# Start-up rescheduling of the weight split, the second batch's transposes and copies, and the first group's vector work

A Trainium2 kernel in raw Bass, reviewed for correctness before it was run.

## The reference

~~~python
import numpy as np
import jax
import jax.numpy as jnp
def _softmax(x, axis=-1):
    return jax.nn.softmax(x, axis=axis)
def _gelu(x):
    return jax.nn.gelu(x, approximate=True)
def _silu(x):
    return jax.nn.silu(x)
def _sigmoid(x):
    return jax.nn.sigmoid(x)
def _layernorm(x, axis=-1, eps=1e-05):
    m = jnp.mean(x, axis=axis, keepdims=True)
    v = jnp.var(x, axis=axis, keepdims=True)
    return (x - m) / jnp.sqrt(v + eps)
def _scatter_add(tgt, idx, src, axis=0):
    return tgt.at[idx].add(src)
def _segment_sum(src, seg, n):
    return jax.ops.segment_sum(src, seg, n)
kernel_name = 'mk_cond_resid_d2_seqx_r4_969e3c'
def setup_inputs(seed: int=0):
    np.random.seed(seed)
    _w = jnp.asarray
    def _rec_inputs():
        import jax
        import jax.numpy as jnp
        _rk = jax.random.key(seed)
        x = -0.0005207 + 1.001 * jax.random.normal(jax.random.fold_in(_rk, 1), (2, 1024, 256), jnp.float32)
        _lenS = 1024 - jax.random.randint(jax.random.fold_in(_rk, 7), (2,), 0, max(1, 1024 // 4) + 1, jnp.int32)
        _lenS2 = 1024 - jax.random.randint(jax.random.fold_in(_rk, 8), (2,), 0, max(1, 1024 // 4) + 1, jnp.int32)
        fside_Bx8_0 = jax.random.uniform(jax.random.fold_in(_rk, 11), (2, 8), jnp.float32, 0.0, 0.556406)
        condB_sharedgateprob = jax.random.uniform(jax.random.fold_in(_rk, 12), (2,), jnp.float32, 0.0, 0.794948)
        itok_B_0_2 = jax.random.randint(jax.random.fold_in(_rk, 13), (2,), 0, 3, jnp.int32)
        return (x, fside_Bx8_0, condB_sharedgateprob, itok_B_0_2)
    x, fside_Bx8_0, condB_sharedgateprob, itok_B_0_2 = _rec_inputs()
    def _L0_cond_setup():
        import jax, jax.numpy as jnp
        import numpy as np
        E, B, S, D, F = (8, 2, 256, 256, 1024)
        key = jax.random.key(seed)
        ks = jax.random.split(key, 9)
        sc_d = 1.0 / np.sqrt(D)
        sc_f = 1.0 / np.sqrt(F)
        hidden_states = jax.random.normal(ks[0], (B, S, D), dtype=jnp.float32)
        gating_probs = jax.nn.softmax(jax.random.normal(ks[1], (B, E), dtype=jnp.float32), axis=-1)
        shared_gate_prob = jax.nn.sigmoid(jax.random.normal(ks[2], (B, 1), dtype=jnp.float32))
        Wg = jax.random.normal(ks[3], (E, D, F), dtype=jnp.float32) * sc_d
        Wu = jax.random.normal(ks[4], (E, D, F), dtype=jnp.float32) * sc_d
        Wd = jax.random.normal(ks[5], (E, F, D), dtype=jnp.float32) * sc_f
        Sg = jax.random.normal(ks[6], (D, F), dtype=jnp.float32) * sc_d
        Su = jax.random.normal(ks[7], (D, F), dtype=jnp.float32) * sc_d
        Sd = jax.random.normal(ks[8], (F, D), dtype=jnp.float32) * sc_f
        return {'hidden_states': hidden_states, 'gating_probs': gating_probs, 'shared_gate_prob': shared_gate_prob, 'Wg': Wg, 'Wu': Wu, 'Wd': Wd, 'Sg': Sg, 'Su': Su, 'Sd': Sd}
    _L0_cond_all = _L0_cond_setup()
    _L0_cond_in = {k: v for k, v in _L0_cond_all.items() if k in ('Wg', 'Wu', 'Wd', 'Sg', 'Su', 'Sd')}
    del _L0_cond_all
    def _L1_cond_setup():
        import jax, jax.numpy as jnp
        import numpy as np
        NEG_INF = -1e+30
        key = jax.random.key(seed)
        k1, k2, k3, k4, k5 = jax.random.split(key, 5)
        B, S, D, A = (16, 256, 256, 64)
        hidden = jax.random.normal(k1, (B, S, D), dtype=jnp.float32)
        W1 = jax.random.normal(k2, (D, A), dtype=jnp.float32) / np.sqrt(D)
        b1 = jax.random.normal(k3, (A,), dtype=jnp.float32) * 0.01
        v = jax.random.normal(k4, (A,), dtype=jnp.float32) / np.sqrt(A)
        prompt_type_ids = jax.random.randint(k5, (B,), 0, 3, dtype=jnp.int32)
        return {'hidden': hidden, 'W1': W1, 'b1': b1, 'v': v, 'prompt_type_ids': prompt_type_ids}
    _L1_cond_all = _L1_cond_setup()
    _L1_cond_in = {k: v for k, v in _L1_cond_all.items() if k in ('W1', 'b1', 'v')}
    del _L1_cond_all
    return {'x': x, 'fside_Bx8_0': fside_Bx8_0, 'condB_sharedgateprob': condB_sharedgateprob, 'itok_B_0_2': itok_B_0_2, 'L0_cond_Wg': _L0_cond_in['Wg'], 'L0_cond_Wu': _L0_cond_in['Wu'], 'L0_cond_Wd': _L0_cond_in['Wd'], 'L0_cond_Sg': _L0_cond_in['Sg'], 'L0_cond_Su': _L0_cond_in['Su'], 'L0_cond_Sd': _L0_cond_in['Sd'], 'L1_cond_W1': _L1_cond_in['W1'], 'L1_cond_b1': _L1_cond_in['b1'], 'L1_cond_v': _L1_cond_in['v']}
def reference(x, fside_Bx8_0, condB_sharedgateprob, itok_B_0_2, L0_cond_Wg, L0_cond_Wu, L0_cond_Wd, L0_cond_Sg, L0_cond_Su, L0_cond_Sd, L1_cond_W1, L1_cond_b1, L1_cond_v):
    import jax
    import jax.numpy as jnp
    def _L0_cond_ref(hidden_states, gating_probs, shared_gate_prob, Wg, Wu, Wd, Sg, Su, Sd):
        import jax, jax.numpy as jnp
        import numpy as np
        E, B, S, D, F = (8, 2, 256, 256, 1024)
        h = hidden_states
        g = jnp.einsum('bsd,edf->ebsf', h, Wg)
        u = jnp.einsum('bsd,edf->ebsf', h, Wu)
        expert_outs = jnp.einsum('ebsf,efd->ebsd', jax.nn.silu(g) * u, Wd)
        expert_output = jnp.einsum('be,ebsd->bsd', gating_probs, expert_outs)
        shared = jnp.einsum('bsf,fd->bsd', jax.nn.silu(h @ Sg) * (h @ Su), Sd)
        sg = shared_gate_prob[:, :, None]
        return (1.0 - sg) * expert_output + sg * shared
    def _L1_cond_ref(hidden, W1, b1, v, prompt_type_ids):
        import jax, jax.numpy as jnp
        import numpy as np
        NEG_INF = -1e+30
        B, S, D = hidden.shape
        attn_in = jnp.tanh(jnp.einsum('bsd,da->bsa', hidden, W1) + b1)
        scores = jnp.einsum('bsa,a->bs', attn_in, v)
        idx = jnp.arange(S)
        j = idx[:, None]
        l = idx[None, :]
        prefix_m = l <= j
        postfix_m = l >= j
        cloze_m = l != j
        pt = prompt_type_ids[:, None, None]
        mask = jnp.where(pt == 0, prefix_m[None], jnp.where(pt == 1, postfix_m[None], cloze_m[None]))
        masked_scores = jnp.where(mask, scores[:, None, :], NEG_INF)
        p = jax.nn.softmax(masked_scores, axis=-1)
        cnt = jnp.sum(mask, axis=-1).astype(hidden.dtype)
        pooled = jnp.einsum('bjl,bld->bjd', p, hidden) / cnt[..., None]
        return pooled
    x = x + _L0_cond_ref(x, fside_Bx8_0, condB_sharedgateprob[:, None], L0_cond_Wg, L0_cond_Wu, L0_cond_Wd, L0_cond_Sg, L0_cond_Su, L0_cond_Sd)
    x = x + _L1_cond_ref(x, L1_cond_W1, L1_cond_b1, L1_cond_v, itok_B_0_2)
    return x
_drawn_inputs = setup_inputs
def setup_inputs(seed=0):
    import zlib
    import numpy as np
    out = dict(_drawn_inputs(seed))
    spreads = {}
    factors = {'L1_cond_W1': 19.605, 'L1_cond_b1': 64.0, 'L1_cond_v': 38.561}
    for name, (base, spread) in spreads.items():
        noise = np.random.default_rng([zlib.crc32(name.encode()), seed]).standard_normal(out[name].shape)
        drawn = base * np.exp(spread * noise) if base else spread * noise
        out[name] = jnp.asarray(drawn.astype(out[name].dtype))
    for name, factor in factors.items():
        out[name] = (out[name] * factor).astype(out[name].dtype)
    return out
~~~

## The kernel before

This version passed the check below.

Parts that the change does not touch are left out, as marked.

~~~python
from contextlib import ExitStack
from math import prod
import concourse.bass as bass
from concourse import mybir
F32 = mybir.dt.float32
F32R = mybir.dt.float32r
I32 = mybir.dt.int32
ALU = mybir.AluOpType
ACT = mybir.ActivationFunctionType
AX_X = mybir.AxisListType.X
P = 128
BANK = 512
NEG_INF = -1e30
XQ = {1: 0, 2: 1, 7: 2, 6: 3, 4: 4, 5: 5, 3: 6}
WQ = {1: 0, 2: 1, 3: 2, 5: 3, 7: 4, 6: 5, 4: 6}
NP = 7
def cond_resid_kernel(nc, x, fside, shared_gate, prompt_type, Wg, Wu, Wd, Sg, Su, Sd, W1, b1, v, out):
    B, S, D = x.shape
    E, _, F = Wg.shape
    A = W1.shape[1]
    KD = D // P
    NT = S // BANK
    NJ = S // P
    NEXP = E + 1
    FT = F // P
    CHUNK = 4
    FIRST = 8
    LAST = 12
    PAIR = 2
    LAG = 2
    HB = LAG + 1
    RING = 6
    RAWS = 2
    JB = BANK // D
    NB = NJ // JB
    PIECE = 2
    XA = D + 2
    LANES = (0, 32, 64)
    LANE = 32
# ... lines 40 to 52 left out
    NU, NG = len(uses), len(groups)
# ... lines 54 to 68 left out
    with ExitStack() as ctx:
# ... lines 70 to 77 left out
        def bank(name):
            return ctx.enter_context(nc.psum_tensor(name, [P, BANK], F32))
        def sem(name):
            return ctx.enter_context(nc.semaphore(name))
# ... lines 82 to 264 left out
        HEAD = 2
        BLOCKS = ("blkmax", "diag", "before", "after")
        JOINS = ("bias", "max1", "max2")
        CARRIED = ("carg", "earg", "cmax")
        EDIAG = tuple(f"ediag{at}" for at in LANES)
        MAXIMA = ("neg", "negr", "negl", "neg0", "neg1")
# ... lines 271 to 276 left out
        COL = e_ps[:, 0:NJ]
        ROW = [ps[:, 0:P] for ps in (g_ps, acc[0][NT - 1])]
        BLK = [ps[:, 0:NJ] for ps in (e_ps, acc[1][NT - 1])]
        MAXB = [[e_ps, e_ps], [acc[d][NT - 1] for d in range(KD)]]
        SUM = [ps[:, 0:XA] for ps in (v_ps[0], g_ps)]
        POOLED = [v_ps[1], *(acc[d][0] for d in range(KD)), v_ps[0]]
        def weights(n):
            hi, lo = (wq_hi, wq_lo) if n % RING < RING // 2 else (wq_hi2, wq_lo2)
            return hi[:, n % RING % (RING // 2)], lo[:, n % RING % (RING // 2)]
        CONST_STEPS = 2 * NT + 2 + 4 + 2 + 1 + 3 + 1 + 1 + 1 + 1 + 6 + 3 + 3 + B * (2 + 4 + 6 + 3)
        SQ = {5: 0, 7: 1, 6: 2, 3: 3}
        BLOCK = {1: (0, 0), 2: (0, 1), 4: (1, 1)}
        ROUNDED = ((1, 2, 4, 7, 6, 5, 3), (1, 2, 7, 6, 4, 5, 3))
        COPIED = (1, 4, 2)
# ... lines 291 to 312 left out
        def load_d(queue, m):
            e, f = uses[m * PAIR]
            d = Wd[e] if e < E else Sd
            queue.dma_start(raw_d[:, m % RAWS, :, :],
                            d[f * P:(f + PAIR) * P, :].rearrange("(j p) d -> p j d", p=P)).then_inc(staged_d[m % RAWS], 16)
        def load_x(queue, b, i):
            queue.dma_start(x_nat[:, b, i * PIECE:(i + 1) * PIECE, :], x_dram[b, i]).then_inc(x_loaded[b][i], 16)
        @block.sync
        def _(sp):
# ... lines 322 to 340 left out
            for m in range(RAWS, NU // PAIR):
                sp.wait_ge(gu_split, (m - RAWS + 1) * PAIR)
                load_gu(sp, m)
                sp.wait_ge(d_split, (m - RAWS + 1) * PAIR)
                load_d(sp, m)
            for b in range(B):
# ... lines 347 to 351 left out
        def _(pool):
            steps = [0]
            t_steps = [0]
            def const(ins):
                steps[0] += 1
                ins.then_inc(const_step, 1)
                pool.wait_ge(const_step, steps[0])
            def t_made(ins):
                t_steps[0] += 1
                ins.then_inc(t_step, 1)
                pool.wait_ge(t_step, t_steps[0])
            nc.gpsimd.memset(zero[:], 0.0).then_inc(ones_ready, 1)
            nc.gpsimd.memset(ones[:], 1.0).then_inc(ones_ready, 1)
            pool.wait_ge(ones_ready, 2)
            nc.gpsimd.affine_select(out=ident[:], in_=ones[:], compare_op=ALU.is_equal, fill=0.0, base=0,
                                    pattern=[[1, P]], channel_multiplier=-1).then_inc(ident_ready, 1)
            def split(src, hi, lo, n, hi_done, hi_count, lo_done):
                nc.gpsimd.tensor_tensor(hi, src, zero[:, 0:1].unsqueeze(2).broadcast_to([P, n, P]),
                                        ALU.add).then_inc(hi_done, 1)
                pool.wait_ge(hi_done, hi_count)
                nc.gpsimd.tensor_tensor(lo, src, hi.bitcast(F32), ALU.subtract).then_inc(lo_done, 1)
            def combine(s, cols):
                w = raw[:, s, :, cols]
# ... lines 375 to 379 left out
            def split_d(n):
                s, j = n // PAIR % RAWS, n % PAIR
                if j == 0:
                    pool.wait_ge(staged_d[s], (n // PAIR // RAWS + 1) * 16)
                if n >= RING:
                    pool.wait_ge(down_done[1], final_group[n - RING] + 1)
                nc.gpsimd.tensor_tensor(wd_hi[:, n % RING, :], raw_d[:, s, j, :], zero[:, 0:1].broadcast_to([P, D]),
                                        ALU.add).then_inc(d_hi_done, 1)
                pool.wait_ge(d_hi_done, n + 1)
                nc.gpsimd.tensor_tensor(wd_lo[:, n % RING, :], raw_d[:, s, j, :], wd_hi[:, n % RING, :].bitcast(F32),
                                        ALU.subtract).then_inc(d_split, 1)
            def combine_pair(m):
                s = m % RAWS
                if m:
                    pool.wait_ge(staged_g[s], (m // RAWS + 1) * 16)
                    pool.wait_ge(staged_u[s], (m // RAWS + 1) * 16)
                    combine(s, slice(0, PAIR * P))
                    return
                hi, lo = weights(0)
                w = raw[:, s, :, 0:P]
                pool.wait_ge(first_g, 16)
                split(w[:, 1:3, :], hi[:, 0:2, :], lo[:, 0:2, :], 2, gu0_hi_done, 1, gu0_split)
                pool.wait_ge(first_u, 16)
                combine(s, slice(0, P))
                split(w[:, 3:8, :], hi[:, 2:NP, :], lo[:, 2:NP, :], NP - 2, gu_hi_done, 1, gu_split)
                pool.wait_ge(staged_g[s], 16)
                pool.wait_ge(staged_u[s], 16)
                combine(s, slice(P, PAIR * P))
            def constants():
# ... lines 409 to 429 left out
            def flags():
                pool.wait_ge(l1_loaded, (2 + 2 * NT) * 16)
                const(nc.gpsimd.tensor_copy(ptype[:], ptype_i[:]))
                const(nc.gpsimd.tensor_scalar(is_pre[:], ptype[:], 0.0, None, ALU.is_equal))
# ... lines 434 to 437 left out
                for flag, w in ((f_before, w_before), (f_after, w_after), (f_self, w_self)):
                    const(nc.gpsimd.tensor_scalar(flag[:], w[:], 1.0, -NEG_INF, ALU.subtract, ALU.mult))
                const(nc.gpsimd.tensor_tensor(cnt_slope[:], w_before[:], w_after[:], ALU.subtract))
                const(nc.gpsimd.tensor_scalar(cnt_rest[:], w_after[:], float(S - 1), None, ALU.mult))
                const(nc.gpsimd.tensor_tensor(cnt_rest[:], cnt_rest[:], w_self[:], ALU.add))
            def masks(b):
# ... lines 444 to 452 left out
                    const(nc.gpsimd.tensor_scalar(blk_part[:], other_way[:], w_after[:, one], None, ALU.mult))
                    const(nc.gpsimd.tensor_tensor(m[:, b, :], m[:, b, :], blk_part[:], ALU.add))
                for m in (mask[:, b, :], blk_mask[:, b, :], blk_mask_to[:, b, :]):
                    const(nc.gpsimd.tensor_scalar(m, m, 1.0, -NEG_INF, ALU.subtract, ALU.mult))
            def make_gates():
                pool.wait_ge(gates_loaded, 2 * 16)
                nc.gpsimd.tensor_scalar(sg_rest[:], sg[:], -1.0, 1.0, ALU.mult, ALU.add).then_inc(gate_step, 1)
                nc.gpsimd.tensor_copy(gates[:, :, E:NEXP], sg[:].unsqueeze(2)).then_inc(gate_step, 1)
                pool.wait_ge(gate_step, 2)
                nc.gpsimd.tensor_tensor(gates[:, :, 0:E], probs[:], sg_rest[:].unsqueeze(2).broadcast_to([P, B, E]),
                                        ALU.mult).then_inc(gate_step, 1)
            EXTRA = {13: constants, 17: flags, 21: lambda: masks(0), 25: lambda: masks(1)}
            combine_pair(0)
            for n in range(NU):
                if n in EXTRA:
                    EXTRA[n]()
                if n % PAIR == 0 and n + PAIR < NU:
                    combine_pair(n // PAIR + 1)
                if n == 0:
                    make_gates()
                split_d(n)
            assert steps[0] == CONST_STEPS
            for b in range(B):
                pool.wait_ge(p_done[3], end_of_b[b] + 1)
                nc.gpsimd.memset(x1[b][:, :, D:XA], 1.0).then_inc(x1_ones, 1)
                nc.gpsimd.memset(e_diag[b][:], 0.0).then_inc(diag_zeroed, 1)
        @block.scalar
        def _(act):
            load_x(act, 0, 1)
            load_w(act, 0, Wg, (0,), slice(1, 3), first_g)
            load_w(act, 0, Wu, (0,), slice(0, 4, 3), first_u)
            act.wait_ge(ones_ready, 2)
            nc.scalar.activation(warm[:], zero[:], ACT.Silu).then_inc(warm_done, 1)
            def copy_xT(b, *blocks):
                for t, k in blocks:
                    act.wait_ge(xT_done, (b * NT + t) * KD + k + 1)
                    nc.scalar.activation(xT[:, b, k, t * BANK:(t + 1) * BANK], acc[k][t][:],
                                         ACT.Copy).then_inc(xT_copied, 1)
            def round_x(b, q):
                if q in SQ:
                    act.wait_ge(s_done[b], SQ[q] + 1)
                elif b == 0:
                    act.wait_ge(xT_done, BLOCK[q][0] * KD + BLOCK[q][1] + 1)
                nc.scalar.activation(xs_hi[b][:, XQ[q], :], x_source(b, q), ACT.Copy).then_inc(xs_hi_done[b], 1)
            def round_w(n):
                act.wait_ge(t_step, 3 * (n // PAIR + 2 if n >= PAIR else n + 1))
                if n >= RING:
                    act.wait_ge(p_done[3], final_group[n - RING] + 1)
                elif n >= RING // 2:
                    act.wait_ge(xT_done, B * KD * NT)
                s, j = n // PAIR % RAWS, n % PAIR
                part = slice(2 if n == 1 else 0, NP)
                nc.scalar.activation(weights(n)[0][:, part, :], raw[:, s, 1 + part.start:8, j * P:(j + 1) * P],
                                     ACT.Copy).then_inc(gu_hi_done, 1)
            def seed(i):
                act.wait_ge(p_done[1], i + 1)
                if i >= 2:
                    act.wait_ge(h_split[0], i - 1)
                elif i == 1:
                    act.wait_ge(xs_split[0], XQ[5] + 1)
                nc.scalar.activation(v_ps[i % 2][:], g_ps[:], ACT.Copy).then_inc(seeded, 1)
# ... lines 514 to 567 left out
            def exp_carry(b, blocks):
                act.wait_ge(dve_l1, DVE_L1["bias", b])
                for j in blocks:
                    n, at = j * P // BANK, slice(j * P % BANK, j * P % BANK + P)
                    src = carry[b][:, j * P:(j + 1) * P]
                    if b == 0:
                        act.wait_ge(max_copied, n + 1)
                    else:
                        act.wait_ge(dve_l1, DVE_L1[f"parg{n}", b])
                        src = MAXB[b][n][:, at]
# ... lines 578 to 590 left out
            def first_bank(k):
                if k == 0:
                    tanh(0)
                elif k == 1:
                    copy_col(0)
                elif k == 2:
                    copy_x1(0, 0)
                elif k == 4:
                    copy_x1(0, 3)
                elif k in (5, 6):
                    copy_max(k - 5)
            def second_bank(k):
                if k == 1:
                    copy_row(0)
                elif k in (2, 3):
                    copy_x1(0, k - 1)
            round_x(0, 1)
            round_x(0, 2)
            act.wait_ge(xs_split[0], 1)
            copy_xT(0, BLOCK[1])
            copy_xT(0, BLOCK[4])
            act.wait_ge(xs_split[0], 2)
            copy_xT(0, BLOCK[2])
            seed(0)
            round_x(0, 4)
            round_x(0, 7)
            act.wait_ge(staged_g[0], 16)
            nc.scalar.activation(weights(1)[0][:, 0:2, :], raw[:, 0, 1:3, P:PAIR * P], ACT.Copy).then_inc(gu1_hi_done, 1)
            gate_first(0)
            round_x(0, 6)
            act.wait_ge(s_done[0], SQ[6] + 1)
            round_x(0, 5)
            keep_p7(0)
            round_x(0, 3)
            keep_v(0)
            round_w(1)
            ROUND_X1 = {3: (1, 2), 4: (7, 6), 5: (4, 5), 6: (3,)}
            for i in range(NG):
                if i + 1 < NG:
                    seed(i + 1)
                gate_second(i)
                first_bank(i - L1_AT)
                if i == 0:
                    round_w(2)
                if i + 1 < NG:
                    gate_first(i + 1)
                round_h(1, i)
                if i + 1 < NG:
                    keep_p7(i + 1)
                round_h(0, i)
                if i + 1 < NG:
                    keep_v(i + 1)
                second_bank(i - L1_AT)
                if i < NT:
                    copy_xT(1, (i, 0), (i, 1))
                if i in round_at:
                    round_w(round_at[i])
                for q in ROUND_X1.get(i, ()):
                    round_x(1, q)
            exp_blocks(0)
            exp_carry(0, range(NJ))
            for n in range(NT):
                round_carry(0, n)
            exp_probs(0, range(NJ))
            tanh(1)
            copy_col(1)
            copy_row(1)
            copy_sum(0)
            copy_x1(1, 0, 1)
            exp_blocks(1)
            copy_x1(1, 2, 3)
            for n in range(NT):
                blocks = range(n * BANK // P, (n + 1) * BANK // P)
                exp_probs(1, blocks)
                if n:
                    copy_sum(1)
                exp_carry(1, blocks)
                round_carry(1, n)
        @block.vector
        def _(dve):
# ... lines 671 to 673 left out
            def combine_x(b, q):
                a11, a12, a21, a22 = (half_of(b, t, k) for t in range(NT) for k in range(KD))
                if b:
                    dve.wait_ge(xs_split[0], NP)
                dst = sum_of(b, q)
                if q == 5:
                    ins = nc.vector.scalar_tensor_tensor(out=dst, in0=a21 if b else acc[0][1][:], scalar=-1.0, in1=a22,
                                                         op0=ALU.mult, op1=ALU.subtract)
                elif q == 7:
                    ins = nc.vector.tensor_tensor(dst, a11, a21 if b else acc[0][1][:], ALU.subtract)
                elif q == 6:
                    dve.wait_ge(s_done[b], SQ[5] + 1)
                    ins = nc.vector.scalar_tensor_tensor(out=dst, in0=sum_of(b, 5), scalar=-1.0, in1=a11,
                                                         op0=ALU.mult, op1=ALU.subtract)
                else:
                    dve.wait_ge(s_done[b], SQ[6] + 1)
                    ins = nc.vector.tensor_tensor(dst, a12, sum_of(b, 6), ALU.subtract)
                ins.then_inc(s_done[b], 1)
            def rest_x(b, q):
                dve.wait_ge(xs_hi_done[b], ROUNDED[b].index(q) + 1)
                if b == 0 and q == 4:
                    dve.wait_ge(xT_copied, COPIED.index(q) + 1)
                nc.vector.tensor_tensor(xs_lo[b][:, XQ[q], :], x_source(b, q),
                                        xs_hi[b][:, XQ[q], :].bitcast(F32), ALU.subtract).then_inc(xs_split[b], 1)
            def rest_w(n):
                dve.wait_ge(gu_hi_done, n + 1)
                hi, lo = weights(n)
                s, j = n // PAIR % RAWS, n % PAIR
                part = slice(2 if n == 1 else 0, NP)
                nc.vector.tensor_tensor(lo[:, part, :], raw[:, s, 1 + part.start:8, j * P:(j + 1) * P],
                                        hi[:, part, :].bitcast(F32), ALU.subtract).then_inc(gu_split, 1)
            rest_x(0, 1)
            rest_x(0, 2)
            dve.wait_ge(xT_done, KD + 1)
            nc.vector.tensor_copy(half_of(0, 1, 0), acc[0][1][:]).then_inc(xT_own, 1)
            dve.wait_ge(xT_copied, COPIED.index(4) + 1)
            combine_x(0, 5)
            dve.wait_ge(xT_own, 1)
            combine_x(0, 7)
            combine_x(0, 6)
            rest_x(0, 7)
            dve.wait_ge(xs_hi_done[0], ROUNDED[0].index(6) + 1)
            dve.wait_ge(xT_copied, COPIED.index(2) + 1)
            combine_x(0, 3)
            for q in (6, 4):
                rest_x(0, q)
            dve.wait_ge(gu1_hi_done, 1)
            nc.vector.tensor_tensor(weights(1)[1][:, 0:2, :], raw[:, 0, 1:3, P:PAIR * P],
                                    weights(1)[0][:, 0:2, :].bitcast(F32), ALU.subtract).then_inc(gu1_split, 1)
            rest_x(0, 5)
            rest_w(1)
            rest_x(0, 3)
            COMBINE_X1 = {2: (5, 7), 3: (6,), 4: (3,)}
            REST_X1 = {4: (1,), 5: (2, 7), 6: (6, 4), 7: (5, 3)}
            dve.wait_ge(gate_step, 3)
            def gate_of(i):
                b, n = groups[i][:2]
                e = uses[n][0]
                return gates[:, b, e:e + 1]
            def second_gate(i):
                dve.wait_ge(p_done[4], i + 1)
                dve.wait_ge(v_copied, i + 1)
                if i:
                    dve.wait_ge(silu1_done, i)
                nc.vector.tensor_tensor(gate1[:], e_ps[:], v_part[:], ALU.add).then_inc(gate1_done, 1)
            def second_up(i):
                dve.wait_ge(p_done[5], i + 1)
                dve.wait_ge(p7_copied, i + 1)
                nc.vector.tensor_tensor(up1[:], v_ps[i % 2][:], p7_sb[:], ALU.add).then_inc(up1_done, 1)
            def hidden_second(i):
                dve.wait_ge(silu1_done, i + 1)
                dve.wait_ge(up1_done, i + 1)
                if i:
                    dve.wait_ge(h_split[1], i)
                nc.vector.scalar_tensor_tensor(out=h1[:], in0=silu1[:], scalar=gate_of(i), in1=up1[:],
                                               op0=ALU.mult, op1=ALU.mult).then_inc(h_done[1], 1)
            def hidden_first(i):
                dve.wait_ge(silu0_done, i + 1)
                dve.wait_ge(p_done[3], i + 1)
                nc.vector.scalar_tensor_tensor(out=v_ps[i % 2][:], in0=silu0[:, i % 2, :], scalar=gate_of(i),
                                               in1=v_ps[i % 2][:], op0=ALU.mult, op1=ALU.mult).then_inc(h_done[0], 1)
            def rest_h(t, i):
                dve.wait_ge(h_hi_done[t], i + 1)
                nc.vector.tensor_tensor(h_lo[t][:, i % HB, :], h_of(t, i), h_hi[t][:, i % HB, :].bitcast(F32),
                                        ALU.subtract).then_inc(h_split[t], 1)
            def add_acc(t, i):
                b = groups[i][0]
                half = slice(t * BANK, (t + 1) * BANK)
                dve.wait_ge(down_done[t], i + 1)
                for d in range(KD):
                    nc.vector.tensor_tensor(xT[:, b, d, half], acc[d][t][:], xT[:, b, d, half],
                                            ALU.add).then_inc(acc_read[t], 1)
            counted = [0]
            def step_done(name, b, ins):
                counted[0] += 1
                assert DVE_L1[name, b] == counted[0], (name, b)
# ... lines 770 to 797 left out
            def carried_maxima(b):
# ... lines 799 to 801 left out
                step_done("earg", b, nc.vector.tensor_tensor(e_blk[:, b, :], score_col[:, b, 0:NJ], BLK[b],
                                                             ALU.subtract))
                after_step("carg", b)
                step_done("cmax", b, nc.vector.tensor_reduce(carry_max[:, b:b + 1], blk_arg[:, b, :], AX_X, ALU.max))
# ... lines 806 to 838 left out
            def rest_carry(b, n):
                half, rows = slice(n * BANK, (n + 1) * BANK), slice(LANES[2], LANES[2] + LANE)
                dve.wait_ge(carry_rounded, b * NT + n + 1)
                nc.vector.tensor_tensor(carry_r[b][rows, half], carry[b][rows, half],
                                        carry_r[b][rows, half].bitcast(F32), ALU.subtract).then_inc(carry_done, 1)
            def rest_sum(b):
                rows = slice(LANES[1], LANES[1] + LANE)
                dve.wait_ge(sum_rounded, b + 1)
                nc.vector.tensor_tensor(blk_sum[rows, b, :], SUM[b][rows, :], blk_sum[rows, b, :].bitcast(F32),
                                        ALU.subtract).then_inc(sum_copied, 1)
            def finish(b, blocks):
                for j in blocks:
                    ps = POOLED[j % len(POOLED)]
                    dve.wait_ge(pool_done, b * NJ + j + 1)
                    step_done(f"den{j}", b, nc.vector.tensor_tensor(den[:, b, j:j + 1], ps[:, D:D + 1],
# ... lines 854 to 857 left out
                    nc.vector.scalar_tensor_tensor(out=x_nat[:, b, j, :], in0=ps[:, 0:D],
                                                   scalar=rden[:, b, j:j + 1], in1=x1[b][:, j, 0:D],
                                                   op0=ALU.mult, op1=ALU.add).then_inc(out_done, 1)
            def second_layer(k):
                if k == 1:
                    dve.wait_ge(const_step, CONST_STEPS)
                    block_maxima(0)
                elif k == 2:
                    max_joins(0)
                elif k == 3:
                    negative_maxima(0)
                elif k == 4:
                    for n in range(NT):
                        spread_out(0, n)
            def second_layer_bank(k):
                if k == 3:
                    carried_maxima(0)
                elif k in (5, 6):
                    prob_args(0, k - 5)
            for i in range(NG):
                second_gate(i)
                if i >= NT and i - 1 in round_at:
                    rest_w(round_at[i - 1])
                second_up(i)
                if i > LAG and groups[i - LAG - 1][3]:
                    add_acc(1, i - LAG - 1)
                hidden_second(i)
                second_layer_bank(i - L1_AT)
                if i >= LAG and groups[i - LAG][3]:
                    add_acc(0, i - LAG)
                hidden_first(i)
                if i < NT:
                    rest_w(i + 2)
                rest_h(1, i)
                rest_h(0, i)
                second_layer(i - L1_AT)
                if i == 2:
                    dve.wait_ge(xT_copied, len(BLOCK) + KD * NT)
                for q in COMBINE_X1.get(i, ()):
                    combine_x(1, q)
                for q in REST_X1.get(i, ()):
                    rest_x(1, q)
            block_weights(0)
            add_acc(0, NG - 1)
            add_acc(1, NG - 1)
            for n in range(NT):
                rest_carry(0, n)
            block_maxima(1)
            max_joins(1)
            carried_maxima(1)
            negative_maxima(1)
            for n in range(NT):
                spread_out(1, n)
            rest_sum(0)
            block_weights(1)
            for n in range(NT):
                prob_args(1, n)
            half = len(POOLED)
            finish(0, range(half))
            rest_carry(1, 0)
# ... lines 918 to 923 left out
        def _(pe):
            def transpose_x(b, *halves):
                n = NJ // NT
                for t in halves:
                    for k in range(KD):
                        for j in range(n):
                            if k == 0 and j % PIECE == 0:
                                pe.wait_ge(x_loaded[b][(t * n + j) // PIECE], 16)
                            mm = nc.tensor.transpose(acc[k][t][:, j * P:(j + 1) * P],
                                                     x_nat[:, b, t * n + j, k * P:(k + 1) * P], ident[:])
                        mm.then_inc(xT_done, 1)
            def keep_busy(n, *banks):
                for k in range(n):
                    nc.tensor.matmul(banks[k % len(banks)][:], blank[:, 0:P], blank[:], start=True, stop=True)
            def three_pass(ps, w_hi, w_lo, a_hi, a_lo, start, stop):
                nc.tensor.matmul(ps, w_hi, a_hi, start=start, stop=False, skip_group_check=True)
                nc.tensor.matmul(ps, w_lo, a_hi, start=False, stop=False, skip_group_check=True)
                return nc.tensor.matmul(ps, w_hi, a_lo, start=False, stop=stop, skip_group_check=True)
            def product(q, i, ps, start):
                b, n = groups[i][:2]
                if i == first_of_b[b]:
                    pe.wait_ge(xs_split[b], XQ[q] + 1)
                hi, lo = weights(n)
                three_pass(ps[:], hi[:, WQ[q], :], lo[:, WQ[q], :], xs_hi[b][:, XQ[q], :], xs_lo[b][:, XQ[q], :],
                           start, True).then_inc(p_done[q], 1)
            def gate_start(i):
                n = groups[i][1]
                if n == 0 and i == 0:
                    pe.wait_ge(gu0_split, 1)
                elif n == 1 and i == 1:
                    pe.wait_ge(gu1_split, 1)
                elif i == first_group[n]:
                    pe.wait_ge(gu_split, n + 1)
                if i:
                    pe.wait_ge(silu0_done, i)
                if i - 2 in bank_users and bank_users[i - 2][1]:
                    pe.wait_ge(*bank_users[i - 2][1])
                product(1, i, g_ps, True)
# ... lines 962 to 964 left out
            def p7(i):
                if i < 2:
                    pe.wait_ge(gu_split, i + 1)
                if i:
                    pe.wait_ge(gate1_done, i)
                if i - 1 in bank_users:
                    pe.wait_ge(*bank_users[i - 1][0])
                product(7, i, e_ps, True)
            def p6(i):
                product(6, i, v_ps[i % 2], False)
            def p4(i):
                pe.wait_ge(p7_copied, i + 1)
                product(4, i, e_ps, False)
            def p5(i):
                pe.wait_ge(v_copied, i + 1)
                product(5, i, v_ps[i % 2], False)
            def p3(i):
                pe.wait_ge(up1_done, i + 1)
                product(3, i, v_ps[i % 2], False)
            def down(t, i):
                b, n, first, end = groups[i]
                if i == first_group[n]:
                    pe.wait_ge(d_split, n + 1)
                if first and acc_before[i]:
                    pe.wait_ge(acc_read[t], KD * acc_before[i])
                elif first:
                    pe.wait_ge(xT_copied, len(BLOCK) + KD * NT)
                pe.wait_ge(h_split[t], i + 1)
                for d in range(KD):
                    cols = slice(d * P, (d + 1) * P)
                    mm = three_pass(acc[d][t][:], wd_hi[:, n % RING, cols], wd_lo[:, n % RING, cols],
                                    h_hi[t][:, i % HB, :], h_lo[t][:, i % HB, :], first, end)
                mm.then_inc(down_done[t], 1)
            def attn(b):
                for t in range(NT):
                    pe.wait_ge(acc_read[t], KD * acc_of_b[b])
                    for k in range(KD):
                        mm = nc.tensor.matmul(e_ps[:], W1_sb[:, k, (1 - t) * A:(1 - t) * A + P],
                                              xT[:, b, k, t * BANK:(t + 1) * BANK], start=t == 0 and k == 0,
                                              stop=t == NT - 1 and k == KD - 1, skip_group_check=True)
                mm.then_inc(attn_done, 1)
            def score_cols(b):
                pe.wait_ge(tanh_done, b + 1)
                n = NJ // NT
                for j in range(n):
                    mm = nc.tensor.matmul(COL[:, j::n], attnT[b][:, j * P:(j + 1) * P], v_sb[:], start=True, stop=True)
                mm.then_inc(col_done, 1)
            def score_rows(b):
# ... lines 1013 to 1023 left out
            def transpose_x1(b, *banks):
                for n in banks:
                    if n >= 2:
                        pe.wait_ge(x1_copied, b * NB + n - 1)
                    for j in range(JB):
                        for k in range(KD):
                            tok = (n * JB + j) * P
                            mm = nc.tensor.transpose(X1[b][n][:, j * D + k * P:j * D + (k + 1) * P],
# ... lines 1032 to 1042 left out
            def pooled(b, blocks):
                for j in blocks:
                    n = b * NJ + j
                    if n >= len(POOLED):
                        pe.wait_ge(out_done, n - len(POOLED) + 1)
                    elif j == len(POOLED) - 1:
                        pe.wait_ge(sum_copied, 1)
                    pe.wait_ge(prob_done, n + 1)
                    nc.tensor.matmul(POOLED[j % len(POOLED)][:, 0:XA], probT[b][:, j, :], x1[b][:, j, 0:XA],
                                     start=True, stop=False, skip_group_check=True)
                pe.wait_ge(sum_copied, b + 1)
                for j in blocks:
                    pe.wait_ge(carry_done, b * NT + j * P // BANK + 1)
                    nc.tensor.matmul(POOLED[j % len(POOLED)][:, 0:XA], carry_r[b][:, j * P:(j + 1) * P],
                                     blk_sum[:, b, :], start=False, stop=True, skip_group_check=True).then_inc(pool_done, 1)
            bank_users = {L1_AT: ((tanh_done, 1), None),
# ... lines 1059 to 1064 left out
            def first_bank(k):
                if k in range(7):
                    pe.wait_ge(gate1_done, L1_AT + k + 1)
                if k == 0:
                    attn(0)
                elif k == 1:
                    score_cols(0)
                elif k == 2:
                    transpose_x1(0, 0)
                elif k == 3:
                    spread_blocks(0)
                elif k == 4:
                    transpose_x1(0, 3)
                elif k in (5, 6):
                    spread_maxima(0, k - 5)
            def second_bank(k):
                if k in range(1, 4):
                    pe.wait_ge(silu0_done, L1_AT + k + 2)
                if k == 1:
                    score_rows(0)
                elif k in (2, 3):
                    transpose_x1(0, k - 1)
            pe.wait_ge(blank_ready, 1)
# ... lines 1088 to 1090 left out
            keep_busy(2, *v_ps)
            transpose_x(0, 1)
            keep_busy(2, e_ps)
            gate_start(0)
            keep_busy(2, e_ps)
            gate_end(0)
            keep_busy(4, e_ps)
            p7(0)
            p6(0)
            for i in range(NG):
                if i == L1_AT:
                    pe.wait_ge(const_step, CONST_STEPS)
                p4(i)
                if i + 1 < NG:
                    gate_start(i + 1)
                p5(i)
                first_bank(i - L1_AT)
                if i >= LAG:
                    down(0, i - LAG)
                if i + 1 < NG:
                    gate_end(i + 1)
                p3(i)
                if i == 0:
                    pe.wait_ge(xs_split[0], NP)
                    pe.wait_ge(xT_own, 1)
                    transpose_x(1, *range(NT))
                if i + 1 < NG:
                    p7(i + 1)
                    p6(i + 1)
                second_bank(i - L1_AT)
                if i >= LAG:
                    down(1, i - LAG)
            for t in range(NT):
                down(t, NG - LAG)
            for t in range(NT):
                down(t, NG - 1)
            attn(1)
            pe.wait_ge(h_split[0], NG)
            block_sums(0, range(2))
            score_cols(1)
            block_sums(0, range(2, 3))
            score_rows(1)
            block_sums(0, range(3, 5))
            spread_blocks(1)
            block_sums(0, range(5, NJ))
            transpose_x1(1, 0, 1)
            pe.wait_ge(row_copied, 2 * B)
            spread_maxima(1, 0)
            pe.wait_ge(dve_l1, DVE_L1["earg", 1])
            spread_maxima(1, 1)
            transpose_x1(1, 2, 3)
            for j in range(0, len(POOLED), HEAD):
                pooled(0, range(j, j + HEAD))
            block_sums(1, range(NJ))
            for j in range(len(POOLED), NJ, HEAD):
                pooled(0, range(j, j + HEAD))
            for j in range(0, NJ, HEAD):
                pooled(1, range(j, j + HEAD))
_INS = ["x", "fside_Bx8_0", "condB_sharedgateprob", "itok_B_0_2", "L0_cond_Wg", "L0_cond_Wu", "L0_cond_Wd",
        "L0_cond_Sg", "L0_cond_Su", "L0_cond_Sd", "L1_cond_W1", "L1_cond_b1", "L1_cond_v"]
def kernel(**inputs):
# ... lines 1152 to 1156 left out
    for name in _INS:
        a = np.ascontiguousarray(inputs[name])
        arrays[f"in_{name}"] = a
        args.append(nc.dram_tensor(f"in_{name}", a.shape, mybir.dt.from_np(a.dtype), kind="ExternalInput").ap())
    args.append(nc.dram_tensor("out_x", inputs["x"].shape, F32, kind="ExternalOutput").ap())
# ... lines 1162 to 1164 left out
~~~

## The change

The change shortens the start of the first layer by spreading the early work over idle engines. GpSimd takes over the low part of weight use 2. VectorE defers the remainders of use 1 and of the last x combination into group 0, behind the operations that the PE array needs sooner. The PE transposes batch 1 before p3(0), and ScalarE spreads the four evacuating copies between its other steps, so the first half's first down-projection no longer waits for the second half's two copies.

~~~diff
--- before.py
+++ after.py
@@ -470,8 +470,12 @@
                     combine_pair(n // PAIR + 1)
                 if n == 0:
                     make_gates()
                 split_d(n)
+                if n == 0:
+                    hi, lo = weights(PAIR)
+                    pool.wait_ge(gu_hi_done, PAIR + 1)
+                    nc.gpsimd.tensor_tensor(lo[:], raw[:, 1, 1:8, 0:P], hi[:].bitcast(F32), ALU.subtract).then_inc(gu_split, 1)
             assert steps[0] == CONST_STEPS
             for b in range(B):
                 pool.wait_ge(p_done[3], end_of_b[b] + 1)
                 nc.gpsimd.memset(x1[b][:, :, D:XA], 1.0).then_inc(x1_ones, 1)
@@ -631,20 +635,28 @@
                 gate_second(i)
                 first_bank(i - L1_AT)
                 if i == 0:
                     round_w(2)
+                elif i == 2:
+                    copy_xT(1, (1, 1))
                 if i + 1 < NG:
                     gate_first(i + 1)
+                if i == 0:
+                    copy_xT(1, (0, 0))
+                elif i == 1:
+                    round_w(3)
                 round_h(1, i)
+                if i == 0:
+                    copy_xT(1, (0, 1))
                 if i + 1 < NG:
                     keep_p7(i + 1)
                 round_h(0, i)
                 if i + 1 < NG:
                     keep_v(i + 1)
                 second_bank(i - L1_AT)
-                if i < NT:
-                    copy_xT(1, (i, 0), (i, 1))
-                if i in round_at:
+                if i == 1:
+                    copy_xT(1, (1, 0))
+                if i in round_at and i:
                     round_w(round_at[i])
                 for q in ROUND_X1.get(i, ()):
                     round_x(1, q)
             exp_blocks(0)
@@ -696,8 +708,10 @@
                 nc.vector.tensor_tensor(xs_lo[b][:, XQ[q], :], x_source(b, q),
                                         xs_hi[b][:, XQ[q], :].bitcast(F32), ALU.subtract).then_inc(xs_split[b], 1)
             def rest_w(n):
                 dve.wait_ge(gu_hi_done, n + 1)
+                if n == PAIR + 1:
+                    dve.wait_ge(gu_split, n)
                 hi, lo = weights(n)
                 s, j = n // PAIR % RAWS, n % PAIR
                 part = slice(2 if n == 1 else 0, NP)
                 nc.vector.tensor_tensor(lo[:, part, :], raw[:, s, 1 + part.start:8, j * P:(j + 1) * P],
@@ -720,13 +734,10 @@
             dve.wait_ge(gu1_hi_done, 1)
             nc.vector.tensor_tensor(weights(1)[1][:, 0:2, :], raw[:, 0, 1:3, P:PAIR * P],
                                     weights(1)[0][:, 0:2, :].bitcast(F32), ALU.subtract).then_inc(gu1_split, 1)
             rest_x(0, 5)
-            rest_w(1)
-            rest_x(0, 3)
             COMBINE_X1 = {2: (5, 7), 3: (6,), 4: (3,)}
             REST_X1 = {4: (1,), 5: (2, 7), 6: (6, 4), 7: (5, 3)}
-            dve.wait_ge(gate_step, 3)
             def gate_of(i):
                 b, n = groups[i][:2]
                 e = uses[n][0]
                 return gates[:, b, e:e + 1]
@@ -744,8 +755,10 @@
                 dve.wait_ge(silu1_done, i + 1)
                 dve.wait_ge(up1_done, i + 1)
                 if i:
                     dve.wait_ge(h_split[1], i)
+                else:
+                    dve.wait_ge(gate_step, 3)
                 nc.vector.scalar_tensor_tensor(out=h1[:], in0=silu1[:], scalar=gate_of(i), in1=up1[:],
                                                op0=ALU.mult, op1=ALU.mult).then_inc(h_done[1], 1)
             def hidden_first(i):
                 dve.wait_ge(silu0_done, i + 1)
@@ -875,20 +888,24 @@
                 elif k in (5, 6):
                     prob_args(0, k - 5)
             for i in range(NG):
                 second_gate(i)
-                if i >= NT and i - 1 in round_at:
+                if i == 0:
+                    rest_x(0, 3)
+                elif i >= NT and i - 1 in round_at:
                     rest_w(round_at[i - 1])
                 second_up(i)
+                if i == 0:
+                    rest_w(1)
                 if i > LAG and groups[i - LAG - 1][3]:
                     add_acc(1, i - LAG - 1)
                 hidden_second(i)
                 second_layer_bank(i - L1_AT)
                 if i >= LAG and groups[i - LAG][3]:
                     add_acc(0, i - LAG)
                 hidden_first(i)
-                if i < NT:
-                    rest_w(i + 2)
+                if i == 1:
+                    rest_w(3)
                 rest_h(1, i)
                 rest_h(0, i)
                 second_layer(i - L1_AT)
                 if i == 2:
@@ -987,9 +1004,9 @@
                     pe.wait_ge(d_split, n + 1)
                 if first and acc_before[i]:
                     pe.wait_ge(acc_read[t], KD * acc_before[i])
                 elif first:
-                    pe.wait_ge(xT_copied, len(BLOCK) + KD * NT)
+                    pe.wait_ge(xT_copied, len(BLOCK) + KD * (t + 1))
                 pe.wait_ge(h_split[t], i + 1)
                 for d in range(KD):
                     cols = slice(d * P, (d + 1) * P)
                     mm = three_pass(acc[d][t][:], wd_hi[:, n % RING, cols], wd_lo[:, n % RING, cols],
@@ -1108,13 +1125,13 @@
                 if i >= LAG:
                     down(0, i - LAG)
                 if i + 1 < NG:
                     gate_end(i + 1)
-                p3(i)
                 if i == 0:
                     pe.wait_ge(xs_split[0], NP)
                     pe.wait_ge(xT_own, 1)
                     transpose_x(1, *range(NT))
+                p3(i)
                 if i + 1 < NG:
                     p7(i + 1)
                     p6(i + 1)
                 second_bank(i - L1_AT)
~~~

## The check

The check is the build for the chip, then a run in the instruction-level simulator with its race detector on. The run must end, and the outputs must be finite and agree with the reference within bounds. The ways it can end:

A. it passes
B. a data race: two accesses to the same memory (SBUF, PSUM or DRAM) that nothing orders, a PSUM bank conflict among them
C. a semaphore race: a wait that different increments can meet, or an increment or clear that is not ordered with a wait and can change what the wait sees
D. deadlock or hang: instructions wait on each other for ever, whether the build finds the cycle, the simulator stops, or the run times out
E. NaN or inf turns up in an output or on the way
F. wrong values: finite, but they differ from the reference by more than the check allows
G. a read of memory that was never written or still holds another tile's data, or an access out of bounds
H. the build refuses the kernel: no space, an operand or instruction that the hardware rules do not allow, or a check of the builder such as low-precision accumulation
I. the chip stops the program with an error

## The review, before the run

**gu_split, now incremented by two engines.** Previously GpSimd gave the first increment (use 0) and VectorE gave all later ones in program order, so a count of n+1 meant that uses 0..n were split. GpSimd now also gives use 2's increment, after `pool.wait_ge(gu_hi_done, PAIR + 1)`.

That count of 3 comes from ScalarE's `round_w(2)`, which follows `gate_second(0)`. The ScalarE step consumes the result of VectorE's `second_gate(0)`. On VectorE the new order is `second_gate(0)`, `rest_x(0, 3)`, `second_up(0)`, `rest_w(1)`. The chain that releases GpSimd therefore leaves VectorE before `rest_w(1)`, and nothing visible orders `rest_w(1)` against GpSimd's increment. While `rest_w(1)` stood before the loop, program order through `second_gate(0)` would have ordered the two.

Two waits ask for exactly 2:
- In `p7(1)`, `if i < 2: pe.wait_ge(gu_split, i + 1)` guards the read of use 1's low weights. The PE gets there after `up1_done`, and `rest_w(1)` is issued only after `second_up(0)`. Use 0 plus GpSimd's use 2 already makes 2, so the wait can pass with use 1's low blocks 2..6 unwritten.
- On SP, `sp.wait_ge(gu_split, (m - RAWS + 1) * PAIR)` at m = 2 also asks for 2. It then reloads raw slot 0, which `rest_w(1)` still reads.

Typical timing hides this. After gate1, GpSimd's increment needs a 512-column Silu, an 896-element ScalarE copy and an 896-element two-input GpSimd subtract, about 3.5 µs in all. `rest_w(1)` needs roughly 2.2 µs if p5 is ready. The values would probably be right in one run, but different increments can meet the wait.

The added `dve.wait_ge(gu_split, n)` with n = 3 orders use 3 after uses 1 and 2. Waits for 3 and above are therefore sound: `gate_start(2)` needs all three increments, and use 3 cannot supply one early. The new guard does not cover the waits for 2.

**gu_hi_done.** The order is GpSimd use 0, then ScalarE uses 1, 2, 3, 4. `round_w(1)` waits for t_step 6, which is after the first split. Safe.

**GpSimd operands.** `raw[:, 1, 1:8, 0:P]` is slot 2 // 2 % 2 = 1, column block 0, seven blocks, matching `lo[:]`. SP reloads slot 1 only at gu_split 4, after GpSimd's read. Safe.

**GpSimd blocking.** Before its new wait it has run `combine_pair(1)` (t_step 9, what `round_w(2)` needs) and `make_gates`. Group 0 on ScalarE up to `round_w(2)` needs nothing later from GpSimd. No cycle.

**Transposes before p3(0).** They wait for xs_split 7. `rest_x(0, 3)` gives it after `second_gate(0)`, which needs only p4(0) and keep_v(0). p3(0) already needed that count. No cycle.

**xT_copied.** Three copies for batch 0, then (0,0), (0,1), (1,0), (1,1) give 4 to 7. `down(0, 0)` waits for 5 and `down(1, 0)` for 7. Each covers the two banks of its half. VectorE's wait for 7 at i = 2 follows `second_gate(2)`, so ScalarE can reach the last copy. Safe.

**round_w(3) at i = 1.** It needs t_step 9 and xT_done 8, both met in group 0. `rest_w(3)` follows `hidden_first(1)`, and ScalarE reaches `round_w(3)` before `round_h(1, 1)`. The `and i` guard drops the old call at i = 0. The old pairing with `rest_w(i + 2)` implies that this call was use 3, so it is not rounded twice.

**gate_step.** The wait for 3 moves into `hidden_second(0)`, the first reader of the gates. Safe.

**Deferred rest_x(0, 3).** Its source buffer is in the omitted lines. The old `seed(1)` waited only for xs_split 6, so sum 3 is not in v_ps[1]. An alias with VectorE scratch cannot be excluded.

Shapes, dtypes and arithmetic are those of the replaced operations; only the engine changes for use 2.

Least trust: the waits for gu_split 2 against the unordered increments of `rest_w(1)` and GpSimd's use 2.

Chances: A 10%, B 9%, C 73%, D 3%, E 0.5%, F 2%, G 1%, H 1%, I 0.5%.

Forecast: C

## The result

The version failed with a semaphore race.

~~~text
SemaphoreRace: SP (I-186) waits for semaphore $140 gu_split >= 2, which can be met by Pool (I-411) (incremented it to 1), DVE (I-4685) (incremented it to 2) and also by Pool (I-411) (incremented it to 1), Pool (I-438) (incremented it to 3): on hardware the wait may pass after either.
~~~

## The repair

A later version passed the same check. Against the failing version:

~~~diff
--- before.py
+++ after.py
@@ -468,18 +468,19 @@
                     EXTRA[n]()
                 if n % PAIR == 0 and n + PAIR < NU:
                     combine_pair(n // PAIR + 1)
                 if n == 0:
                     make_gates()
                 split_d(n)
                 if n == 0:
                     hi, lo = weights(PAIR)
                     pool.wait_ge(gu_hi_done, PAIR + 1)
+                    pool.wait_ge(gu_split, PAIR)
                     nc.gpsimd.tensor_tensor(lo[:], raw[:, 1, 1:8, 0:P], hi[:].bitcast(F32), ALU.subtract).then_inc(gu_split, 1)
             assert steps[0] == CONST_STEPS
             for b in range(B):
                 pool.wait_ge(p_done[3], end_of_b[b] + 1)
                 nc.gpsimd.memset(x1[b][:, :, D:XA], 1.0).then_inc(x1_ones, 1)
                 nc.gpsimd.memset(e_diag[b][:], 0.0).then_inc(diag_zeroed, 1)
         @block.scalar
         def _(act):
             load_x(act, 0, 1)
~~~

## Why

`gu_split` counts how many uses of the expert weights have been split. A wait for n+1 is meant to say that uses 0 to n are done. This holds for every n only if the increments arrive in the order of the uses.

In the failing version the first four increments come from two engines:
- Use 0: GpSimd, in `split(w[:, 3:8, :], ..., gu_hi_done, 1, gu_split)`.
- Use 1: VectorE, in `rest_w(1)`, which the change moved into group 0 behind `second_up(0)`.
- Use 2: GpSimd, in the added subtract that ends in `.then_inc(gu_split, 1)`.
- Use 3: VectorE, in `rest_w(3)`.

The only wait added before GpSimd's second increment is `pool.wait_ge(gu_hi_done, PAIR + 1)`, a count of 3. ScalarE's `round_w(2)` gives that third increment after `gate_second(0)`. `gate_second(0)` consumes the result of `second_gate(0)`, which VectorE issues before `rest_w(1)`. Nothing makes GpSimd wait until `rest_w(1)` has finished.

On SP, the first trip of `for m in range(RAWS, NU // PAIR)` has m = 2. Its `sp.wait_ge(gu_split, (m - RAWS + 1) * PAIR)` asks for 2. Two sets of increments reach 2: GpSimd's first plus VectorE's first, or both of GpSimd's.

The message lists exactly these two sets. The values can be matched to lines by counting. GpSimd has two increments in the printed code. VectorE's increment to 2 must be `rest_w(1)`, because `rest_w(3)` first waits for 3. In the simulated run VectorE made the 2 and Pool (I-438) made the 3, so the intended order occurred. The objection is that nothing enforces it.

The PE's `p7(1)` also waits for 2, through `if i < 2: pe.wait_ge(gu_split, i + 1)`. By reading, it has the same fault; the message names only SP.

The repair is one line before GpSimd's subtract: `pool.wait_ge(gu_split, PAIR)`. GpSimd's own first increment supplies 1, and only `rest_w(1)` can supply the other, since `rest_w(3)` waits for 3. The increments now follow the chain GpSimd, VectorE, GpSimd, VectorE. A count of 2 means uses 0 and 1, for SP and PE alike.

This cures the fault, because the missing order now exists in the program. It closes no cycle: `rest_w(1)` needs nothing that GpSimd does after that wait, and the later version passed.

The existing `dve.wait_ge(gu_split, n)` in `rest_w` stays. It orders use 3 after GpSimd's use 2, the other half of the same chain. The rest of the change is unchanged in the passing version and is not the cause: the transposes before `p3(0)`, the spread `copy_xT` calls, the `xT_copied` count per half, `round_w(3)`, the `gate_step` wait and the deferred `rest_x(0, 3)`.

Not settled: whether leaving `rest_w(1)` before the loop would have been enough for the checker (not run), and what the added wait costs in time. The bodies of `gate_second` and `load_gu` are left out, so their part in the chain is inferred from the printed callers and waits.

## On a chip

It could do harm, depending on timing: if GpSimd finished use 2 before VectorE finished `rest_w(1)`, SP could reload raw slot 0 while it is still being read, and `p7(1)` could read low weights not yet written. This rests on the code and on the Trainium skill's overview page, "Trainium Architecture — The Big Picture", by which engines run in parallel and are ordered only through semaphores. No chip run is shown, and the simulated run happened to take the intended order.

## The review in hindsight

The review was right, and the deciding step was to ask what releases GpSimd's new increment: "The chain that releases GpSimd therefore leaves VectorE before `rest_w(1)`". It then looked for every wait on a count of 2 and found SP's at m = 2, the one the tool reported, as well as `p7(1)`. It also kept apart the likely outcome of a single run from the missing order. The message bears this out, since in the run VectorE did make 2 and Pool made 3. It rightly did not take `dve.wait_ge(gu_split, n)` as cover for the waits on 2. No real flaw shows in that argument.

## What to carry to other kernels

When work that increments a counting semaphore moves to a second engine, write down the increments in their intended order and, wherever one comes from another engine than the one before, find the wait that forces it after that one. A consumer's count of n stands for the first n pieces only if no later increment can arrive before all of those have. A guard on one increment does not order the increments before it among themselves: here the wait for 3 ahead of use 3 left the waits for 2 open. Check as well whether the same change moved another producer and so took away an order that program order used to give.
